# Node products widened to the full 128-row contraction, an earlier start for the table product, and a new order of picks in the max pass

A Trainium2 kernel in raw Bass, reviewed for correctness before it was run.

## The reference

~~~python
import numpy as np
import jax
import jax.numpy as jnp
def _softmax(x, axis=-1):
    return jax.nn.softmax(x, axis=axis)
def _gelu(x):
    return jax.nn.gelu(x, approximate=True)
def _silu(x):
    return jax.nn.silu(x)
def _sigmoid(x):
    return jax.nn.sigmoid(x)
def _layernorm(x, axis=-1, eps=1e-05):
    m = jnp.mean(x, axis=axis, keepdims=True)
    v = jnp.var(x, axis=axis, keepdims=True)
    return (x - m) / jnp.sqrt(v + eps)
def _scatter_add(tgt, idx, src, axis=0):
    return tgt.at[idx].add(src)
def _segment_sum(src, seg, n):
    return jax.ops.segment_sum(src, seg, n)
kernel_name = 'mk_gnn_preln_d2_gnn_r8_315edd'
def setup_inputs(seed: int=0):
    np.random.seed(seed)
    _w = jnp.asarray
    def _rec_inputs():
        import jax
        import jax.numpy as jnp
        _gk = jax.random.key(seed)
        x = 0.0001712 + 1 * jax.random.normal(jax.random.fold_in(_gk, 1), (12500, 16), jnp.float32)
        _s = jax.random.randint(jax.random.fold_in(_gk, 2), (200000,), 0, 12500, jnp.int32)
        _d = jax.random.randint(jax.random.fold_in(_gk, 3), (200000,), 0, 12500, jnp.int32)
        _loop = jnp.arange(12500, dtype=jnp.int32)
        src = jnp.concatenate([_s, _d, _loop])
        dst = jnp.concatenate([_d, _s, _loop])
        _o = jnp.argsort(dst, stable=True)
        src = src[_o]
        dst = dst[_o]
        edge_attr_8 = 0.000714719 + 1.00021 * jax.random.normal(jax.random.fold_in(_gk, 12), (412500, 8), jnp.float32)
        edge_weight1 = jax.random.uniform(jax.random.fold_in(_gk, 14), (412500, 1), jnp.float32, 0.0, 1)
        return (x, src, dst, edge_attr_8, edge_weight1)
    x, src, dst, edge_attr_8, edge_weight1 = _rec_inputs()
    def _L0_gnn_setup():
        import jax, jax.numpy as jnp
        import numpy as np
        N_NODES = 6250
        N_EDGES = 50000
        D = 16
        E_FEAT = 8
        N_LAYERS = 3
        BN_EPS = 1e-05
        def _nnconv(x, src, dst, edge_attr, ew, eb, rw, rb):
            W = (edge_attr @ ew + eb).reshape(edge_attr.shape[0], x.shape[1], rw.shape[1])
            xj = x[src]
            msg = jnp.einsum('ei,eio->eo', xj, W)
            agg = jax.ops.segment_sum(msg, dst, num_segments=x.shape[0])
            return agg + x @ rw + rb
        def _batchnorm(x, gamma, beta):
            mean = jnp.mean(x, axis=0)
            var = jnp.mean(jnp.square(x - mean), axis=0)
            return (x - mean) * jax.lax.rsqrt(var + BN_EPS) * gamma + beta
        key = jax.random.key(seed)
        ks = jax.random.split(key, 12)
        x = jax.random.normal(ks[0], (N_NODES, D), dtype=jnp.float32)
        edge_index = jax.random.randint(ks[1], (2, N_EDGES), 0, N_NODES, dtype=jnp.int64)
        edge_attr = jax.random.normal(ks[2], (N_EDGES, E_FEAT), dtype=jnp.float32)
        s = 0.1
        edge_w = jax.random.normal(ks[3], (N_LAYERS, E_FEAT, D * D), dtype=jnp.float32) * s
        edge_b = jax.random.normal(ks[4], (N_LAYERS, D * D), dtype=jnp.float32) * s
        root_w = jax.random.normal(ks[5], (N_LAYERS, D, D), dtype=jnp.float32) * s
        root_b = jax.random.normal(ks[6], (N_LAYERS, D), dtype=jnp.float32) * s
        bn_gamma = jnp.ones((N_LAYERS - 1, D), dtype=jnp.float32)
        bn_beta = jnp.zeros((N_LAYERS - 1, D), dtype=jnp.float32)
        pred_w = jax.random.normal(ks[7], (D, D), dtype=jnp.float32) * s
        pred_b = jax.random.normal(ks[8], (D,), dtype=jnp.float32) * s
        return {'x': x, 'edge_index': edge_index, 'edge_attr': edge_attr, 'edge_w': edge_w, 'edge_b': edge_b, 'root_w': root_w, 'root_b': root_b, 'bn_gamma': bn_gamma, 'bn_beta': bn_beta, 'pred_w': pred_w, 'pred_b': pred_b}
    _L0_gnn_all = _L0_gnn_setup()
    _L0_gnn_in = {k: v for k, v in _L0_gnn_all.items() if k in ('edge_w', 'edge_b', 'root_w', 'root_b', 'bn_gamma', 'bn_beta', 'pred_w', 'pred_b')}
    del _L0_gnn_all
    def _L1_gnn_setup():
        import jax, jax.numpy as jnp
        import numpy as np
        N_NODES = 25000
        N_RAND_EDGES = 800000
        D = 16
        key = jax.random.key(seed)
        k1, k2, k3, k4, k5, k6 = jax.random.split(key, 6)
        inputs = jax.random.normal(k1, (N_NODES, D), dtype=jnp.float32)
        src_r = jax.random.randint(k2, (N_RAND_EDGES,), 0, N_NODES, dtype=jnp.int32)
        dst_r = jax.random.randint(k3, (N_RAND_EDGES,), 0, N_NODES, dtype=jnp.int32)
        loop = jnp.arange(N_NODES, dtype=jnp.int32)
        src = jnp.concatenate([src_r, loop])
        dst = jnp.concatenate([dst_r, loop])
        E = src.shape[0]
        timestamp = jax.random.uniform(k4, (E, 1), dtype=jnp.float32)
        W = jax.random.normal(k5, (D, D), dtype=jnp.float32) * (1.0 / np.sqrt(D))
        b = jax.random.normal(k6, (D,), dtype=jnp.float32) * 0.01
        return {'inputs': inputs, 'timestamp': timestamp, 'W': W, 'b': b, 'src': src, 'dst': dst}
    _L1_gnn_all = _L1_gnn_setup()
    _L1_gnn_in = {k: v for k, v in _L1_gnn_all.items() if k in ('W', 'b')}
    del _L1_gnn_all
    return {'x': x, 'src': src, 'dst': dst, 'edge_attr_8': edge_attr_8, 'edge_weight1': edge_weight1, 'L0_gnn_edge_w': _L0_gnn_in['edge_w'], 'L0_gnn_edge_b': _L0_gnn_in['edge_b'], 'L0_gnn_root_w': _L0_gnn_in['root_w'], 'L0_gnn_root_b': _L0_gnn_in['root_b'], 'L0_gnn_bn_gamma': _L0_gnn_in['bn_gamma'], 'L0_gnn_bn_beta': _L0_gnn_in['bn_beta'], 'L0_gnn_pred_w': _L0_gnn_in['pred_w'], 'L0_gnn_pred_b': _L0_gnn_in['pred_b'], 'L1_gnn_W': _L1_gnn_in['W'], 'L1_gnn_b': _L1_gnn_in['b']}
def reference(x, src, dst, edge_attr_8, edge_weight1, L0_gnn_edge_w, L0_gnn_edge_b, L0_gnn_root_w, L0_gnn_root_b, L0_gnn_bn_gamma, L0_gnn_bn_beta, L0_gnn_pred_w, L0_gnn_pred_b, L1_gnn_W, L1_gnn_b):
    import jax
    import jax.numpy as jnp
    def _L0_gnn_ref(x, edge_index, edge_attr, edge_w, edge_b, root_w, root_b, bn_gamma, bn_beta, pred_w, pred_b):
        import jax, jax.numpy as jnp
        import numpy as np
        N_NODES = 6250
        N_EDGES = 50000
        D = 16
        E_FEAT = 8
        N_LAYERS = 3
        BN_EPS = 1e-05
        def _nnconv(x, src, dst, edge_attr, ew, eb, rw, rb):
            W = (edge_attr @ ew + eb).reshape(edge_attr.shape[0], x.shape[1], rw.shape[1])
            xj = x[src]
            msg = jnp.einsum('ei,eio->eo', xj, W)
            agg = jax.ops.segment_sum(msg, dst, num_segments=x.shape[0])
            return agg + x @ rw + rb
        def _batchnorm(x, gamma, beta):
            mean = jnp.mean(x, axis=0)
            var = jnp.mean(jnp.square(x - mean), axis=0)
            return (x - mean) * jax.lax.rsqrt(var + BN_EPS) * gamma + beta
        src, dst = (edge_index[0], edge_index[1])
        h = x
        for i in range(N_LAYERS - 1):
            h = _nnconv(h, src, dst, edge_attr, edge_w[i], edge_b[i], root_w[i], root_b[i])
            h = _batchnorm(h, bn_gamma[i], bn_beta[i])
            h = jax.nn.relu(h)
        h = _nnconv(h, src, dst, edge_attr, edge_w[-1], edge_b[-1], root_w[-1], root_b[-1])
        h = jax.nn.relu(h)
        return h @ pred_w + pred_b
    def _L1_gnn_ref(inputs, timestamp, W, b, src, dst):
        import jax, jax.numpy as jnp
        import numpy as np
        N_NODES = 25000
        N_RAND_EDGES = 800000
        D = 16
        msg = inputs[src] * timestamp
        h = jax.ops.segment_max(msg, dst, num_segments=inputs.shape[0])
        return h @ W.T + b
    edge_index = jnp.stack([src, dst])
    h = jnp.maximum(_layernorm(x, axis=-1), 0.0)
    x = x + _L0_gnn_ref(h, edge_index, edge_attr_8, L0_gnn_edge_w, L0_gnn_edge_b, L0_gnn_root_w, L0_gnn_root_b, L0_gnn_bn_gamma, L0_gnn_bn_beta, L0_gnn_pred_w, L0_gnn_pred_b)
    h = jnp.maximum(_layernorm(x, axis=-1), 0.0)
    x = x + _L1_gnn_ref(h, edge_weight1, L1_gnn_W, L1_gnn_b, src, dst)
    return x
_drawn_inputs = setup_inputs
def setup_inputs(seed=0):
    import zlib
    import numpy as np
    out = dict(_drawn_inputs(seed))
    spreads = {'L0_gnn_bn_gamma': (1.0, 0.2), 'L0_gnn_bn_beta': (0.0, 0.1)}
    factors = {'L0_gnn_root_b': 7.875, 'L1_gnn_b': 8.0}
    for name, (base, spread) in spreads.items():
        noise = np.random.default_rng([zlib.crc32(name.encode()), seed]).standard_normal(out[name].shape)
        drawn = base * np.exp(spread * noise) if base else spread * noise
        out[name] = jnp.asarray(drawn.astype(out[name].dtype))
    for name, factor in factors.items():
        out[name] = (out[name] * factor).astype(out[name].dtype)
    return out
~~~

## The kernel before

This version passed the check below.

Parts that the change does not touch are left out, as marked.

~~~python
import numpy as np
import concourse.bass as bass
from concourse import mybir
from contextlib import ExitStack
F32, BF16, F16, I32 = mybir.dt.float32, mybir.dt.bfloat16, mybir.dt.float16, mybir.dt.int32
F32R = mybir.dt.float32r
ALU = mybir.AluOpType
ACT = mybir.ActivationFunctionType
AX = mybir.AxisListType
P = 128
N, D, EF, E, LAYERS = 12500, 16, 8, 412500, 3
FB = EF + 1
ROW = FB * D
ZONES = 4
NEAR = 25
NB = ZONES * NEAR
LANES = N // NB
DIGITS = P - LANES
NPAD = NB * P
T = 26
CHUNKS = 124
STREAM = T * CHUNKS
EPAD = P * STREAM
SLOTS = 2
GB = 5
GROUPS = NB // GB
CW = ROW + D
PER_BANK = 512 // CW
TP_CONV, TP_MAX = 11, 12
TP_KEYS = max(TP_CONV, TP_MAX)
TH = -(-TP_CONV // 2)
LOTS = ((0, TH), (TH, TP_CONV))
PAIR = 2
PIECES = [[(k, min(PAIR, b - a - k)) for k in range(0, b - a, PAIR)] for a, b in LOTS]
TILES = 3
DEEP = PAIR * D
LOT = TILES * DEEP
BANKS = 4
HEAD = 4
ROW_SLOTS = 5
W0, W1, W2 = 104, 64, 62
KEY_LOADS = 3
LOOK = 2 * GB
LOOKS = NB // LOOK
FOUND = GB * W2
PE_EDGES = TP_KEYS * P
FAR = 2.0 ** 90
BIG = 1.5e38
ROUND = 1.5 * 2.0 ** 23
LN_EPS = BN_EPS = 1e-5
# ... lines 51 to 57 left out
def build(nc, io):
    ctx = ExitStack()
    def sb(name, shape, dt=F32):
        return ctx.enter_context(nc.sbuf_tensor(name, shape, dt))
    def sem(name):
        return Count(ctx.enter_context(nc.semaphore(name)))
    def slots(make, name, *a):
        return [make(f"{name}{s}", *a) for s in range(SLOTS)]
    with ctx:
        conv_table = nc.dram_tensor("conv_table", (NPAD, ROW), F32, kind="Internal").ap()
        max_table = nc.dram_tensor("max_table", (NPAD, D), F32, kind="Internal").ap()
        scanned = nc.dram_tensor("scanned", (EPAD, D), F32, kind="Internal").ap()
        key_rows = nc.dram_tensor("key_rows", (1 + DIGITS, CHUNKS, PE_EDGES), F16, kind="Internal").ap()
# ... lines 71 to 73 left out
        scanned_rows = scanned.rearrange("(p t) c -> p (t c)", p=P)
        src = sb("src", [P, STREAM], I32)
        same = sb("same", [P, STREAM], BF16)
        same_first = sb("same_first", [P, CHUNKS])
        x = sb("x_res", [P, NB, D])
        h = sb("h", [P, NB, D])
        agg = sb("agg", [P, NB, D])
        root = sb("root", [P, NB, D])
        tmp = sb("tmp", [P, NB, D])
        ident = sb("ident", [P, P])
        ones = sb("ones", [P, P])
        lanes = sb("lanes", [P, P])
        conv_w = sb("conv_w", [GB * D + 1, GB * CW])
        lin_w = sb("lin_w", [GB * D + 1, 2, GB * D])
        gamma = sb("gamma", [P, LAYERS - 1, D])
        beta = sb("beta", [P, LAYERS - 1, D])
        ends_i = sb("ends_i", [P, NB], I32)
        rank = sb("rank", [P, 3, NB])
        rank_i = sb("rank_i", [P, NB], I32)
        node_id = sb("node_id", [P, NB])
        row_first = sb("row_first", [W0, 1])
        row_level = sb("row_level", [W0, LOOKS])
        digits = [sb(f"digits{k}", [W0, W1 + 1], BF16) for k in range(2)]
        edge_w = sb("edge_w", [LOT, PAIR * ROW])
        stat = sb("stat", [P, NB])
        stat2 = sb("stat2", [P, NB])
# ... lines 100 to 112 left out
        carry_hi = sb("carry_hi", [P, NB, D])
        idx = slots(sb, "idx", [P, T], I32)
        G = slots(sb, "gathered", [P, T, ROW])
        attr_pair = sb("attr_pair", [P, SLOTS * T * EF])
        attr = [attr_pair[:, s * T * EF:(s + 1) * T * EF].rearrange("p (t f) -> p t f", f=EF) for s in range(SLOTS)]
        attr1 = [attr_pair[:, s * T:(s + 1) * T] for s in range(SLOTS)]
        pe_attr = slots(sb, "pe_attr", [P, TP_CONV, FB])
        msg_flat = sb("msg", [P, 448])
        msg = msg_flat[:, 0:D * T].rearrange("p (d t) -> p d t", t=T)
        flags = slots(sb, "flags", [P, D, T], BF16)
        run_pair = sb("run_pair", [P, SLOTS, T, D])
        run = [run_pair[:, s, :, :] for s in range(SLOTS)]
        parts = [sb(f"part{k}", [P, ZONES * NEAR, D], F32R) for k in range(2)]
        zone_lane = sb("zone_lane", [P, ZONES])
        hot_line = sb("hot_line", [P, 2])
        key_pair = sb("key_pair", [P, SLOTS, PE_EDGES], F16)
        keys = [key_pair[:, s, :] for s in range(SLOTS)]
        apart = slots(sb, "apart", [P, PE_EDGES], F16)
        hot_key = slots(sb, "hot_key", [P, ZONES, PE_EDGES], F32R)
        xe = slots(sb, "xe", [P, 2 * LOT])
        xeT = sb("xeT", [LOT, P])
        dst = G[1][:, :, :].rearrange("p t c -> p (t c)")[:, 0:STREAM].bitcast(I32)
        pe_src, pe_tmp = (t[0:CHUNKS, :, :].rearrange("p b d -> p (b d)")[:, 0:PE_EDGES].bitcast(I32)
                          for t in (agg, tmp))
        hs = slots(sb, "hs", [P, GB * D + 1])
        hT = slots(sb, "hT", [GB * D + 1, P])
        rows = slots(sb, "rows", [P, GB, ROW])
        g_rows = G[1][:, 0:3 * GB, :]
        row_slots = rows + [g_rows[:, k * GB:(k + 1) * GB, :] for k in range(3)]
        g_words = [g[:, :, :].rearrange("p t c -> p (t c)").bitcast(I32) for g in G]
        run_words = run_pair[:, :, :, :].rearrange("p s t d -> p (s t d)").bitcast(I32)
        found_places = [g_words[0][:, k * FOUND:(k + 1) * FOUND] for k in range(12)]
        found_places += [run_words[:, k * FOUND:(k + 1) * FOUND] for k in range(2)]
        found_places += [msg_flat[:, 0:FOUND].bitcast(I32), g_words[1][:, STREAM:STREAM + FOUND]]
        TAIL = len(found_places)
        found_places += [g_words[1][:, STREAM - k * FOUND:STREAM - (k - 1) * FOUND] for k in range(1, 4)]
        found = [found_places[g % len(found_places)].rearrange("p (b w) -> p b w", w=W2) for g in range(GROUPS)]
        look_flat = key_pair[:, :, :].rearrange("p s e -> p (s e)").bitcast(I32)
# ... lines 151 to 154 left out
        pT = [ctx.enter_context(nc.psum_tensor(f"pT{s}", [P, 512], F32)) for s in range(SLOTS)]
        pY = [ctx.enter_context(nc.psum_tensor(f"pY{s}", [P, 3, 512], F32)) for s in range(SLOTS)]
        pE = [pY[0][:, 0, 0:PAIR * ROW], pY[0][:, 1, 0:PAIR * ROW], pT[0][:, P:P + PAIR * ROW]]
        pA = pT[1]
        pG = [b[:, 0:NEAR * D] for b in (pY[0][:, 2, :], pY[1][:, 0, :], pY[1][:, 1, :], pY[1][:, 2, :])]
        s_first = sem("s_first")
        s_x = sem("s_x")
        s_dst = sem("s_dst")
        s_in = sem("s_in")
        s_w = sem("s_w")
        s_init = sem("s_init")
        s_free = slots(sem, "s_free")
        s_idx = slots(sem, "s_idx")
        s_run = slots(sem, "s_run")
        s_scan = slots(sem, "s_scan")
        s_flags = slots(sem, "s_flags")
# ... lines 171 to 212 left out
        first_loads = [(row_first, io["row_first"]), (rows_two, io["pieces"]), (counting, io["counting"]),
                       (node_id, io["node_id"])]
        node_loads = [(x, io["x"]), (ident, io["ident"]), (conv_w, io["conv_w"][0]), (root, io["digit_rows"])]
        dst_loads = [(dst, io["dst"])]
        loads = [(pe_src, io["pe_src"]), (src, io["src"]), (lanes, io["lanes"]),
                 (ones, io["real"]), (lin_w, io["lin_w"]), (gamma, io["gamma"]), (beta, io["beta"]),
                 (edge_i, io["borders"]), (zone_lane, io["zone_lane"]), (hot_line, io["hot_line"]),
                 (row_i, io["borders_row"]), (edge_w, io["edge_w"][0])]
        def sync_start(e):
            for lot, s in ((first_loads, s_first), (node_loads, s_x), (dst_loads, s_dst), (loads, s_in)):
                for tile, ap in lot:
                    e.dma_start(tile[tuple(slice(None) for _ in tile.shape)], ap).then_inc(s.sem, 16)
        on("sync")(sync_start)
        bump(s_in, 16 * len(loads))
        IN_ALL = s_in.n
        FIRST_ALL = bump(s_first, 16 * len(first_loads))
        NODE_ALL = bump(s_x, 16 * len(node_loads))
        DST_ALL = bump(s_dst, 16 * len(dst_loads))
        def step(e, ins):
            ins.then_inc(s_step.sem, 1)
            s_step.n += 1
            e.wait_ge(s_step.sem, s_step.n)
        def tt(e, out, a, b, op):
            return e.tensor_tensor(out, a, b, op)
        INIT_ALL = 2 + 4 * SLOTS
        def vector_start(e):
            for s in range(SLOTS):
                e.memset(hs[s][:, :], 1.0).then_inc(s_init.sem, 1)
                e.memset(scan[s][:, :, :], 0.0).then_inc(s_init.sem, 1)
                e.memset(pe_attr[s][:, :, :], 1.0).then_inc(s_init.sem, 1)
                e.memset(xe[s][:, :], 0.0).then_inc(s_init.sem, 1)
                e.sem_inc(s_free[s].sem, 1)
            e.memset(carry[:, D:D + 1], 1.0).then_inc(s_init.sem, 1)
            e.wait_ge(s_first.sem, FIRST_ALL)
            e.wait_ge(s_init.sem, INIT_ALL - 1)
        def vector_parts(e):
            e.wait_ge(s_x.sem, NODE_ALL)
            step(e, e.memset(parts[1][:, :, :].bitcast(F32), 0.0))
            step(e, e.tensor_copy(parts[0][:, :, :], root[:, :, :]))
        def whole_parts(e, out, of, by, middle):
# ... lines 253 to 255 left out
        def vector_same(e):
# ... lines 257 to 260 left out
            step(e, e.tensor_copy(same_first[:, :], firsts))
            e.memset(firsts, 0.0).then_inc(s_init.sem, 1)
        def vector_masks(e):
            e.wait_ge(s_in.sem, IN_ALL)
# ... lines 265 to 339 left out
                step(e, e.reciprocal(stat2[:, :], stat[:, :]))
                step(e, tt(e, tmp[:, :, :], h[:, :, :], spread(stat2[:, :]), ALU.mult))
                step(e, e.tensor_scalar(h[:, :, :], tmp[:, :, :], 0.0, None, ALU.max))
            on("vector")(vec)
            def act(e):
                e.wait_ge(s_v.sem, v0)
                e.activation(stat[:, :], stat2[:, :], ACT.Sqrt).then_inc(s_a.sem, 1)
            on("scalar")(act)
            publish_h()
        def publish_h():
            bump(s_v)
            on("vector")(lambda e: e.memset(sink[:, :], 0.0).then_inc(s_v.sem, 1))
        def node_product(weights, width, evacuate, wait_weights=None):
            v_ready = s_v.n
            b = {k: [c.n for c in cs] for k, cs in
                 dict(hs=s_hs, tr=s_tr, hT=s_hT, mm=s_mm, rows=s_rows).items()}
            per_bank = 512 // width if width * GB > 512 else GB
            pieces = [(k, min(per_bank, GB - k)) for k in range(0, GB, per_bank)]
            it = GROUPS // SLOTS
            def act_stage(e, i, s):
                hf = h[:, :, :].rearrange("p b d -> p (b d)")
                e.copy(hs[s][:, 0:GB * D], hf[:, bass.ds((i * SLOTS + s) * GB * D, GB * D)]
                       ).then_inc(s_hs[s].sem, 1)
            def act_pair(e, i, more):
                for s in range(SLOTS):
                    gate(e, "act", s_tr[s], i + (b["tr"][s] + 1))
                    if more:
                        act_stage(e, i + 1, s)
                    gate(e, "act", s_mm[s], i + b["mm"][s])
                    e.copy(hT[s][:, :], pT[s][0:GB * D + 1, 0:P]).then_inc(s_hT[s].sem, 1)
            def act(e):
                e.wait_ge(s_v.sem, v_ready)
                for s in range(SLOTS):
                    e.wait_ge(s_tr[s].sem, b["tr"][s])
                    act_stage(e, 0, s)
                with e.Fori(0, it - 1) as i:
                    act_pair(e, i, True)
                act_pair(e, it - 1, False)
            on("scalar")(act)
            def pe_turn(e, i, s):
                gate(e, "pe", s_hs[s], i + (b["hs"][s] + 1))
                e.transpose(pT[s][0:GB * D + 1, 0:P], hs[s][:, :], ident[:, :]).then_inc(s_tr[s].sem, 1)
            def pe_pair(e, i, more):
                for s in range(SLOTS):
                    gate(e, "pe", s_hT[s], i + (b["hT"][s] + 1))
                    if more:
                        pe_turn(e, i + 1, s)
                    gate(e, "pe", s_rows[s], i + b["rows"][s])
                    for n, (k, m) in enumerate(pieces):
                        ins = e.matmul(pY[s][:, n, 0:m * width], hT[s][:, :],
                                       weights[:, k * width:(k + m) * width], start=True, stop=True)
                    ins.then_inc(s_mm[s].sem, 1)
            def pe(e):
                if wait_weights is not None:
                    e.wait_ge(wait_weights[0].sem, wait_weights[1])
                for s in range(SLOTS):
                    pe_turn(e, 0, s)
                with e.Fori(0, it - 1) as i:
                    pe_pair(e, i, True)
                pe_pair(e, it - 1, False)
            on("tensor")(pe)
            evacuate(pieces, it, b)
            for cs in (s_hs, s_tr, s_hT, s_mm, s_rows):
                for c in cs:
                    bump(c, it)
        def table_product(wait_weights):
            def evacuate(pieces, it, b):
                stored = [sem(f"s_store{len(programs['sync'])}_{r}") for r in range(ROW_SLOTS)]
                flat = root[:, :, :].rearrange("p b d -> p (b d)")
                def vec(e):
                    for g in range(GROUPS):
                        s, r = g % SLOTS, g % ROW_SLOTS
                        gate(e, "dve", s_mm[s], g // SLOTS + b["mm"][s] + 1)
                        if g >= ROW_SLOTS:
                            gate(e, "dve", stored[r], g // ROW_SLOTS * 16)
                        for n, (k, m) in enumerate(pieces):
                            ps = pY[s][:, n, 0:m * CW].rearrange("p (b c) -> p b c", c=CW)
                            e.tensor_copy(row_slots[r][:, k:k + m, :], ps[:, :, 0:ROW])
                            ins = e.tensor_copy(flat[:, g * (GB * D) + k * D:g * (GB * D) + (k + m) * D].rearrange(
                                "p (b d) -> p b d", d=D), ps[:, :, ROW:CW])
                        ins.then_inc(s_rows[s].sem, 1)
                on("vector")(vec)
                def sp(e):
                    for g in range(GROUPS):
                        s, r = g % SLOTS, g % ROW_SLOTS
                        gate(e, "sp", s_rows[s], g // SLOTS + b["rows"][s] + 1)
                        e.dma_start(conv_rows[:, g * GB:(g + 1) * GB, :], row_slots[r][:, :, :]
                                    ).then_inc(stored[r].sem, 16)
                    for r in range(ROW_SLOTS):
                        e.wait_ge(stored[r].sem, 16 * len(range(r, GROUPS, ROW_SLOTS)))
                    e.sem_inc(s_tab.sem, 1)
                on("sync")(sp)
                bump(s_tab)
            node_product(conv_w, CW, evacuate, wait_weights)
        def residual_product(weights):
            def evacuate(pieces, it, b):
                (k, m), = pieces
                flat = x[:, :, :].rearrange("p b d -> p (b d)")
                def vec(e):
                    with e.Fori(0, it) as i:
                        for s in range(SLOTS):
                            gate(e, "dve", s_mm[s], i + b["mm"][s] + 1)
                            there = flat[:, bass.ds((i * SLOTS + s) * GB * D, GB * D)]
                            e.tensor_tensor(there, there, pY[s][:, 0, 0:GB * D], ALU.add).then_inc(s_rows[s].sem, 1)
                on("vector")(vec)
            node_product(weights, D, evacuate)
        def pool_gather(name, table, width, steps, iters, ready):
            got = slots(sem, f"s_got_{name}")
            b_idx = [c.n for c in s_idx]
            def pool(e):
                for c, v in ready:
                    e.wait_ge(c.sem, v)
                with e.Fori(0, iters) as i:
                    for s in range(SLOTS):
                        gate(e, "pool", s_idx[s], i + (b_idx[s] + 1))
                        for t in range(steps):
                            e.indirect_dma_start(
                                out=G[s][:, t, 0:width], out_offset=None, in_=table[:, :],
                                in_offset=bass.IndirectOffsetOnAxis(ap=idx[s][:, t:t + 1], axis=0)
                            ).then_inc(got[s].sem, 16)
# ... lines 460 to 462 left out
            return got
        def node_gather(name, indices, table, width, ready, vec_group):
            b_free = [c.n for c in s_free]
            iters = GROUPS // SLOTS
# ... lines 467 to 531 left out
        def edges(name, table, width, attr_dram, attr_width, ready, is_max, v_parts, keyed):
# ... lines 533 to 641 left out
            def act_turn(e, c, half):
# ... lines 643 to 645 left out
                gate(e, "act", s_prod, number(c) * (2 * TILES) + (TILES * half + b_prod))
                e.copy(xeT[:, :], pT[0][0:LOT, 0:P]).then_inc(s_xeT.sem, 1)
            def act_factors(e, c):
                i, s = c
                gate(e, "act", loaded, i * 16 + 16)
                if is_max:
                    gate(e, "act", s_multiplied, number(c) + b_mul)
                    e.copy(pA[:, 0:T], attr1[s]).then_inc(s_factors.sem, 1)
                else:
                    gate(e, "act", s_multiplied, number(c) * 2 + (b_mul - 1))
                    e.copy(pe_attr[s][:, :, 0:EF], attr[s][:, tg:T, :]).then_inc(s_pe_factors.sem, 1)
                    gate(e, "act", s_multiplied, number(c) * 2 + b_mul)
                    e.copy(pA[:, 0:tg * EF], attr[s][:, 0:tg, :].rearrange("p t f -> p (t f)")
# ... lines 659 to 664 left out
            def act_store(e, c):
                i, s = c
                gate(e, "act", s_scan[s], i + (b_scan[s] + 1))
                gate(e, "act", s_runfree, i + b_rf)
                e.copy(run[s][:, :, :], scan[s][:, :, :].rearrange("p d t -> p t d")).then_inc(s_run[s].sem, 1)
            def act_body(e, c, c1, c3):
                act_turn(e, c1, 0)
# ... lines 672 to 681 left out
            def act(e):
                e.wait_ge(s_init.sem, INIT_ALL + is_max)
                act_body(e, None, (0, 0), (1, 0))
                act_body(e, (0, 0), (0, 1), (1, 1))
# ... lines 686 to 698 left out
            MARKS = 3 if is_max else 4
# ... lines 700 to 712 left out
            def body(e, c, c1, c2, got):
# ... lines 714 to 721 left out
                def need(k):
                    gate(e, "dve", s_step, n * MARKS + (base[0] + k))
                def next_picks(*js):
                    for j in js:
                        if c1 is not None and j < tp:
                            pick(e, c1, j)
                def head_picks(*js):
                    for j in js:
                        if c2 is not None:
                            pick(e, c2, j)
                def pool_columns_read():
                    if c2 is not None:
                        indices(e, (i + 1, s))
                def first_row():
                    by, join = (ALU.add, ALU.max) if is_max else (ALU.mult, ALU.add)
                    return mark(e.scalar_tensor_tensor(msg[:, :, 0], scan[1 - s][:, :, T - 1],
                                                       same_first[:, bass.ds(n, 1)], msg[:, :, 0], by, join))
                def flat(t):
                    return t[:, :, :].rearrange("p d t -> p (d t)")
                def rows_of(a, b):
                    return msg[:, :, a:b].rearrange("p d t -> p t d")
                gate(e, "dve", s_factors, n + (b_fac + 1))
                gate(e, "dve", got[s], i * (16 * tg) + 16 * tg)
                if is_max:
                    by = pA[:, 0:T].unsqueeze(2).to_broadcast([P, T, D])
                    m_g = mark(tt(e, rows_of(0, tg), g[:, 0:tg, 0:D], by[:, 0:tg, :], ALU.mult))
                    next_picks(2)
                    need(m_g)
                    pool_columns_read()
                    next_picks(3, 4)
                    gate(e, "dve", s_pick, n * tp + (tp + b_pick))
                    m_p = mark(tt(e, rows_of(tg, T), xe[s][:, 0:tp * D].rearrange("p (t d) -> p t d", d=D),
                                  by[:, tg:T, :], ALU.mult))
                    next_picks(5)
                    need(m_p)
                    e.sem_inc(s_multiplied.sem, 1)
                else:
                    g4 = g[:, :, :].rearrange("p t (d f) -> p t d f", f=FB)
                    factors = pA[:, 0:tg * EF].rearrange("p (t f) -> p t f", f=EF)
                    def total(a, b):
                        return mark(e.tensor_reduce(
                            rows_of(a, b), g[:, a:b, :].rearrange("p t (d f) -> p t d f", f=FB), AX.X, ALU.add))
                    m_g = mark(tt(e, g4[:, 0:tg, :, 0:EF], g4[:, 0:tg, :, 0:EF],
                                  factors.unsqueeze(2).to_broadcast([P, tg, D, EF]), ALU.mult))
                    next_picks(2)
                    need(m_g)
                    m_tg = total(0, tg)
                    next_picks(3)
                    need(m_tg)
                    pool_columns_read()
                    next_picks(4)
                    lot_product(e, c, 1)
                    next_picks(5)
                    gate(e, "dve", s_multiplied, n * 2 + (b_mul + 2))
                    m_tp = total(tg, T)
                    need(m_tp)
                e.sem_inc(s_free[s].sem, 1)
                m_f = first_row()
                next_picks(6)
                need(m_f)
                gate(e, "dve", s_flags[s], i + (b_flags[s] + 1))
                gate(e, "dve", s_run[s], i + b_run[s])
                e.tensor_tensor_scan(flat(scan[s]), flat(flags[s]), flat(msg), 0.0,
                                     ALU.add if is_max else ALU.mult,
                                     ALU.max if is_max else ALU.add).then_inc(s_scan[s].sem, 1)
                next_picks(7, 8, 9)
                if not is_max and c1 is not None:
                    lot_product(e, c1, 0)
                next_picks(*range(10, tp))
                head_picks(0, 1)
                gate(e, "dve", s_scan[s], i + (b_scan[s] + 1))
                assert marks[0] == MARKS
            got = pool_gather(name, table, width, tg, iters, ready)
            def indices(e, c):
                i, s = c
                return e.tensor_scalar(idx[s][:, 0:tg], src[:, bass.ds(number(c) * T, tg)],
                                       0.0, None, ALU.add).then_inc(s_idx[s].sem, 1)
            def vec(e):
# ... lines 800 to 803 left out
                for j in range(tp):
                    pick(e, (0, 0), j)
                    if j == 9 and not is_max:
                        lot_product(e, first, 0)
                for j in range(2):
# ... lines 809 to 837 left out
        def hand_over_vec():
            v = bump(s_v)
            on("vector")(lambda e: e.memset(sink[:, :], 0.0).then_inc(s_v.sem, 1))
            return v
        def last_of(e, level, width, cols):
            r = rank[:, level, cols]
            step(e, e.tensor_scalar(r, r, -1.0, 0.0, ALU.add, ALU.max))
# ... lines 845 to 916 left out
        def look_ends(groups):
# ... lines 918 to 926 left out
            on("vector")(vec)
        def nodes(name, is_max, normed=False):
            run_last = run[(CHUNKS - 1) % SLOTS]
            run_v = s_run[(CHUNKS - 1) % SLOTS].n
# ... lines 931 to 956 left out
            def pe(e):
                e.wait_ge(s_v.sem, v0 + 1)
                e.transpose(pT[0][0:D, 0:P], state[:, :], ident[:, :]).then_inc(s_p.sem, 1)
                e.wait_ge(s_v.sem, v0 + 2)
                e.transpose(pT[1][:, 0:D], carry_row[:, :], ident[0:D, 0:D]).then_inc(s_p.sem, 1)
                e.wait_ge(s_v.sem, v0 + 3)
                for s in range(SLOTS):
# ... lines 964 to 1013 left out
            on("vector")(vec_all)
        def batch_norm(layer):
            p0, v0, a0 = s_p.n, s_v.n, s_a.n
            bump(s_p, 2)
# ... lines 1018 to 1022 left out
            def vec(e):
# ... lines 1024 to 1031 left out
                e.wait_ge(s_p.sem, p0 + 2)
                e.tensor_scalar(bn[:, 1, :], pT[0][:, 0:D], 1.0 / N, BN_EPS, ALU.mult, ALU.add
                                ).then_inc(s_v.sem, 1)
                e.wait_ge(s_a.sem, a0 + 1)
                step(e, e.reciprocal(bn[:, 3, :], bn[:, 2, :]))
                step(e, tt(e, bn[:, 3, :], bn[:, 3, :], gamma[:, layer, :], ALU.mult))
                step(e, tt(e, tmp[:, :, :], agg[:, :, :], over_blocks(bn[:, 3, :]), ALU.mult))
                step(e, tt(e, tmp[:, :, :], tmp[:, :, :], over_blocks(beta[:, layer, :]), ALU.add))
                step(e, e.tensor_scalar(h[:, :, :], tmp[:, :, :], 0.0, None, ALU.max))
            on("vector")(vec)
            def pe(e):
                for k in range(2):
                    e.wait_ge(s_v.sem, v0 + 1 + k)
                    e.matmul(pT[0][:, 0:D], ones[:, :], bn[:, 0, :], start=True, stop=True
                             ).then_inc(s_p.sem, 1)
            on("tensor")(pe)
            def act(e):
                e.wait_ge(s_v.sem, v0 + 3)
                e.activation(bn[:, 2, :], bn[:, 1, :], ACT.Sqrt).then_inc(s_a.sem, 1)
            on("scalar")(act)
            publish_h()
        on("vector")(look_digits)
        look_gathers()
        look_group(0, 1)
        on("vector")(vector_parts)
        norm_relu()
        for layer in range(LAYERS):
            if layer == 0:
                look_group(2)
            v_parts = parts_of_h()
            if layer == 0:
                on("vector")(vector_same)
                on("vector")(lambda e: e.sem_inc(s_cleared.sem, 1))
                look_group(*range(3, LOOKS))
                masks_and_keys()
                look_ends(range(0, 8))
                keyed, second_keys = first_keys("conv0")
            table_product((s_w, s_w.n) if layer else (s_x, NODE_ALL))
            if layer == 0:
                look_ends(range(8, GROUPS))
                second_keys()
                first_hots(keyed, TP_CONV)
            edges(f"conv{layer}", conv_table, ROW, io["attr"], EF, [(s_tab, s_tab.n)], False,
                  v_parts, keyed)
            if layer < LAYERS - 1:
                def load_w(e, prod=s_prod.n, nxt=layer + 1):
                    e.wait_ge(s_prod.sem, prod)
                    e.dma_start(conv_w[:, :], io["conv_w"][nxt]).then_inc(s_w.sem, 16)
                    e.dma_start(edge_w[:, :], io["edge_w"][nxt]).then_inc(s_w.sem, 16)
                on("sync")(load_w)
                bump(s_w, 32)
            keyed, second_keys = first_keys(f"after{layer}")
            second_keys()
            nodes(f"end{layer}", False, layer < LAYERS - 1)
            first_hots(keyed, TP_CONV if layer < LAYERS - 1 else TP_MAX)
            if layer < LAYERS - 1:
                batch_norm(layer)
            else:
                def last_relu(e):
                    step(e, e.tensor_scalar(h[:, :, :], agg[:, :, :], 0.0, None, ALU.max))
                on("vector")(last_relu)
                publish_h()
        residual_product(lin_w[:, 0, :])
        all_rows = [c.n for c in s_rows]
        def order_x(e):
# ... lines 1097 to 1103 left out
        def store_h(e):
            e.wait_ge(s_v.sem, h_ready)
            e.dma_start(max_table.rearrange("(p b) c -> p b c", p=P), h[:, :, :]).then_inc(max_stored.sem, 16)
        on("sync")(store_h)
# ... lines 1108 to 1114 left out
        publish_h()
        residual_product(lin_w[:, 1, :])
        done = [c.n for c in s_rows]
        def write_out(e):
# ... lines 1119 to 1122 left out
        on("sync")(write_out)
        block = ctx.enter_context(nc.Block())
        def attach(decorate, name):
            @decorate
            def _(e):
                for f in programs[name]:
                    f(e)
        attach(block.sync, "sync")
        attach(block.gpsimd, "gpsimd")
        attach(block.scalar, "scalar")
        attach(block.vector, "vector")
        attach(block.tensor, "tensor")
def kernel(**inputs):
    import concourse.bacc as _bacc
    from concourse.bass_utils import run_bass_kernel_spmd as _run
    def streams(a, fill):
        a = np.asarray(a).reshape(E, -1)
        out = np.full((EPAD, a.shape[1]), fill, a.dtype)
        out[:E] = a
        return out.reshape(P, -1)
    def diagonal(n, blocks, width, bias):
        out = np.zeros((n * D + 1, n * width), np.float32)
        for b in range(n):
            out[b * D:(b + 1) * D, b * width:(b + 1) * width] = blocks
            out[n * D, b * width:(b + 1) * width] = bias
        return out
    f = {k: np.asarray(v) for k, v in inputs.items()}
    dst = streams(f["dst"], NPAD - 1)
    first, last = dst[:, 0], dst[:, -1]
    none = np.full(1, -1, dst.dtype)
    prev_last, prev_first = np.concatenate([none, last[:-1]]), np.concatenate([none, first[:-1]])
    next_first = np.concatenate([first[1:], none])
    x = np.zeros((NPAD, D), np.float32)
    x[:N] = f["x"]
    conv_w, edge_w = [], []
    for layer in range(LAYERS):
        ew = f["L0_gnn_edge_w"][layer].reshape(EF, D, D).transpose(1, 2, 0)
        eb = f["L0_gnn_edge_b"][layer].reshape(D, D, 1)
        rows = np.concatenate([ew, eb], axis=2).reshape(D, ROW)
        block = np.concatenate([rows, f["L0_gnn_root_w"][layer]], axis=1)
        bias = np.concatenate([np.zeros(ROW, np.float32), f["L0_gnn_root_b"][layer]])
        conv_w.append(diagonal(GB, block, CW, bias))
        edge_w.append(np.tile(diagonal(PAIR, block[:, :ROW], ROW, bias[:ROW])[:-1], (TILES, 1)))
    lin_w = np.stack([diagonal(GB, f["L0_gnn_pred_w"], D, f["L0_gnn_pred_b"]),
                      diagonal(GB, f["L1_gnn_W"].T, D, f["L1_gnn_b"])], axis=1)
    order = np.arange(P)
    real = order < LANES
    near = np.arange(NEAR)
    digit_rows = np.zeros((P, ZONES, NEAR, D), np.float32)
    for k, digit in enumerate((near % ZONES, near // ZONES % ZONES, near // ZONES ** 2)):
        digit_rows[LANES + k] = -(digit == np.arange(ZONES)[:, None])[:, :, None].astype(np.float32)
    digit_rows = digit_rows.reshape(P, NB, D)
    pieces = dst.reshape(-1)[::W2].reshape(W0, W1)
    arrays = {
        "src": streams(f["src"], 0), "dst": dst, "attr": streams(f["edge_attr_8"], 0),
        "weight": streams(f["edge_weight1"], 0),
        "x": x.reshape(P, NB, D),
        "ident": np.eye(P, dtype=np.float32),
        "node_id": np.arange(NPAD, dtype=np.float32).reshape(P, NB),
        "row_first": np.concatenate([np.zeros(1, dst.dtype), dst.reshape(-1)[W1 * W2::W1 * W2]]
                                    ).astype(np.float32)[:, None],
        "pieces": np.concatenate([pieces, np.concatenate([np.zeros((1, W1), pieces.dtype), pieces[:-1]])], axis=1),
        "counting": np.broadcast_to((NB * order + np.arange(LOOK)[:, None]).reshape(-1).astype(np.float32),
                                    (W0, LOOK * P)),
        "edge_w": np.stack(edge_w),
        "zone_lane": -(np.where(real, ZONES * order, 0)[:, None] + np.arange(ZONES)).astype(np.float32),
        "hot_line": np.where(real[:, None], [[-1.0, 1.0]], [[FAR, 0.0]]).astype(np.float32),
        "digit_rows": digit_rows,
        "pe_src": streams(f["src"], 0).reshape(P, CHUNKS, T)[:, :, T - TP_KEYS:].transpose(1, 2, 0).reshape(
            CHUNKS, PE_EDGES),
        "lanes": np.broadcast_to(order.astype(np.float32), (P, P)),
        "real": np.broadcast_to(real.astype(np.float32)[:, None], (P, P)),
        "lin_w": lin_w, "conv_w": np.stack(conv_w),
        "gamma": np.broadcast_to(f["L0_gnn_bn_gamma"], (P, LAYERS - 1, D)),
        "beta": np.broadcast_to(f["L0_gnn_bn_beta"], (P, LAYERS - 1, D)),
# ... lines 1198 to 1202 left out
    io = {k[3:]: nc.dram_tensor(k, v.shape, mybir.dt.from_np(v.dtype), kind="ExternalInput").ap()
          for k, v in arrays.items()}
    io["out"] = nc.dram_tensor("out", (P, NB, D), F32, kind="ExternalOutput").ap()
# ... lines 1206 to 1209 left out
~~~

## The change

The node products now run on square operands. `hs`, `hT`, `conv_w` and `lin_w` are padded from 81 to 128 with zeros, so transpose, copy and matmul all use the whole array. In layers 1 and 2 the table product starts once `h` is published and no longer waits for the split of `h` into `parts`. In the max pass, picks 5 and 6 move behind the scan, so the scan, and the store that depends on it, start earlier.

~~~diff
--- before.py
+++ after.py
@@ -82,10 +82,10 @@
         tmp = sb("tmp", [P, NB, D])
         ident = sb("ident", [P, P])
         ones = sb("ones", [P, P])
         lanes = sb("lanes", [P, P])
-        conv_w = sb("conv_w", [GB * D + 1, GB * CW])
-        lin_w = sb("lin_w", [GB * D + 1, 2, GB * D])
+        conv_w = sb("conv_w", [P, GB * CW])
+        lin_w = sb("lin_w", [P, 2, GB * D])
         gamma = sb("gamma", [P, LAYERS - 1, D])
         beta = sb("beta", [P, LAYERS - 1, D])
         ends_i = sb("ends_i", [P, NB], I32)
         rank = sb("rank", [P, 3, NB])
@@ -133,10 +133,10 @@
         xeT = sb("xeT", [LOT, P])
         dst = G[1][:, :, :].rearrange("p t c -> p (t c)")[:, 0:STREAM].bitcast(I32)
         pe_src, pe_tmp = (t[0:CHUNKS, :, :].rearrange("p b d -> p (b d)")[:, 0:PE_EDGES].bitcast(I32)
                           for t in (agg, tmp))
-        hs = slots(sb, "hs", [P, GB * D + 1])
-        hT = slots(sb, "hT", [GB * D + 1, P])
+        hs = slots(sb, "hs", [P, P])
+        hT = slots(sb, "hT", [P, P])
         rows = slots(sb, "rows", [P, GB, ROW])
         g_rows = G[1][:, 0:3 * GB, :]
         row_slots = rows + [g_rows[:, k * GB:(k + 1) * GB, :] for k in range(3)]
         g_words = [g[:, :, :].rearrange("p t c -> p (t c)").bitcast(I32) for g in G]
@@ -233,12 +233,13 @@
             s_step.n += 1
             e.wait_ge(s_step.sem, s_step.n)
         def tt(e, out, a, b, op):
             return e.tensor_tensor(out, a, b, op)
-        INIT_ALL = 2 + 4 * SLOTS
+        INIT_ALL = 2 + 5 * SLOTS
         def vector_start(e):
             for s in range(SLOTS):
-                e.memset(hs[s][:, :], 1.0).then_inc(s_init.sem, 1)
+                e.memset(hs[s][:, 0:GB * D + 1], 1.0).then_inc(s_init.sem, 1)
+                e.memset(hs[s][:, GB * D + 1:P], 0.0).then_inc(s_init.sem, 1)
                 e.memset(scan[s][:, :, :], 0.0).then_inc(s_init.sem, 1)
                 e.memset(pe_attr[s][:, :, :], 1.0).then_inc(s_init.sem, 1)
                 e.memset(xe[s][:, :], 0.0).then_inc(s_init.sem, 1)
                 e.sem_inc(s_free[s].sem, 1)
@@ -348,10 +349,10 @@
             publish_h()
         def publish_h():
             bump(s_v)
             on("vector")(lambda e: e.memset(sink[:, :], 0.0).then_inc(s_v.sem, 1))
-        def node_product(weights, width, evacuate, wait_weights=None):
-            v_ready = s_v.n
+        def node_product(weights, width, evacuate, wait_weights=None, h_ready=None):
+            v_ready = s_v.n if h_ready is None else h_ready
             b = {k: [c.n for c in cs] for k, cs in
                  dict(hs=s_hs, tr=s_tr, hT=s_hT, mm=s_mm, rows=s_rows).items()}
             per_bank = 512 // width if width * GB > 512 else GB
             pieces = [(k, min(per_bank, GB - k)) for k in range(0, GB, per_bank)]
@@ -365,9 +366,9 @@
                     gate(e, "act", s_tr[s], i + (b["tr"][s] + 1))
                     if more:
                         act_stage(e, i + 1, s)
                     gate(e, "act", s_mm[s], i + b["mm"][s])
-                    e.copy(hT[s][:, :], pT[s][0:GB * D + 1, 0:P]).then_inc(s_hT[s].sem, 1)
+                    e.copy(hT[s][:, :], pT[s][:, 0:P]).then_inc(s_hT[s].sem, 1)
             def act(e):
                 e.wait_ge(s_v.sem, v_ready)
                 for s in range(SLOTS):
                     e.wait_ge(s_tr[s].sem, b["tr"][s])
@@ -377,9 +378,9 @@
                 act_pair(e, it - 1, False)
             on("scalar")(act)
             def pe_turn(e, i, s):
                 gate(e, "pe", s_hs[s], i + (b["hs"][s] + 1))
-                e.transpose(pT[s][0:GB * D + 1, 0:P], hs[s][:, :], ident[:, :]).then_inc(s_tr[s].sem, 1)
+                e.transpose(pT[s][:, 0:P], hs[s][:, :], ident[:, :]).then_inc(s_tr[s].sem, 1)
             def pe_pair(e, i, more):
                 for s in range(SLOTS):
                     gate(e, "pe", s_hT[s], i + (b["hT"][s] + 1))
                     if more:
@@ -401,9 +402,9 @@
             evacuate(pieces, it, b)
             for cs in (s_hs, s_tr, s_hT, s_mm, s_rows):
                 for c in cs:
                     bump(c, it)
-        def table_product(wait_weights):
+        def table_product(wait_weights, h_ready):
             def evacuate(pieces, it, b):
                 stored = [sem(f"s_store{len(programs['sync'])}_{r}") for r in range(ROW_SLOTS)]
                 flat = root[:, :, :].rearrange("p b d -> p (b d)")
                 def vec(e):
@@ -429,9 +430,9 @@
                         e.wait_ge(stored[r].sem, 16 * len(range(r, GROUPS, ROW_SLOTS)))
                     e.sem_inc(s_tab.sem, 1)
                 on("sync")(sp)
                 bump(s_tab)
-            node_product(conv_w, CW, evacuate, wait_weights)
+            node_product(conv_w, CW, evacuate, wait_weights, h_ready)
         def residual_product(weights):
             def evacuate(pieces, it, b):
                 (k, m), = pieces
                 flat = x[:, :, :].rearrange("p b d -> p (b d)")
@@ -747,13 +748,13 @@
                     m_g = mark(tt(e, rows_of(0, tg), g[:, 0:tg, 0:D], by[:, 0:tg, :], ALU.mult))
                     next_picks(2)
                     need(m_g)
                     pool_columns_read()
-                    next_picks(3, 4)
+                    next_picks(3)
                     gate(e, "dve", s_pick, n * tp + (tp + b_pick))
                     m_p = mark(tt(e, rows_of(tg, T), xe[s][:, 0:tp * D].rearrange("p (t d) -> p t d", d=D),
                                   by[:, tg:T, :], ALU.mult))
-                    next_picks(5)
+                    next_picks(4)
                     need(m_p)
                     e.sem_inc(s_multiplied.sem, 1)
                 else:
                     g4 = g[:, :, :].rearrange("p t (d f) -> p t d f", f=FB)
@@ -776,15 +777,18 @@
                     m_tp = total(tg, T)
                     need(m_tp)
                 e.sem_inc(s_free[s].sem, 1)
                 m_f = first_row()
-                next_picks(6)
+                if not is_max:
+                    next_picks(6)
                 need(m_f)
                 gate(e, "dve", s_flags[s], i + (b_flags[s] + 1))
                 gate(e, "dve", s_run[s], i + b_run[s])
                 e.tensor_tensor_scan(flat(scan[s]), flat(flags[s]), flat(msg), 0.0,
                                      ALU.add if is_max else ALU.mult,
                                      ALU.max if is_max else ALU.add).then_inc(s_scan[s].sem, 1)
+                if is_max:
+                    next_picks(5, 6)
                 next_picks(7, 8, 9)
                 if not is_max and c1 is not None:
                     lot_product(e, c1, 0)
                 next_picks(*range(10, tp))
@@ -1057,17 +1061,18 @@
         norm_relu()
         for layer in range(LAYERS):
             if layer == 0:
                 look_group(2)
+            h_ready = s_v.n if layer else None
             v_parts = parts_of_h()
             if layer == 0:
                 on("vector")(vector_same)
                 on("vector")(lambda e: e.sem_inc(s_cleared.sem, 1))
                 look_group(*range(3, LOOKS))
                 masks_and_keys()
                 look_ends(range(0, 8))
                 keyed, second_keys = first_keys("conv0")
-            table_product((s_w, s_w.n) if layer else (s_x, NODE_ALL))
+            table_product((s_w, s_w.n) if layer else (s_x, NODE_ALL), h_ready)
             if layer == 0:
                 look_ends(range(8, GROUPS))
                 second_keys()
                 first_hots(keyed, TP_CONV)
@@ -1139,10 +1144,10 @@
         a = np.asarray(a).reshape(E, -1)
         out = np.full((EPAD, a.shape[1]), fill, a.dtype)
         out[:E] = a
         return out.reshape(P, -1)
-    def diagonal(n, blocks, width, bias):
-        out = np.zeros((n * D + 1, n * width), np.float32)
+    def diagonal(n, blocks, width, bias, deep=P):
+        out = np.zeros((deep, n * width), np.float32)
         for b in range(n):
             out[b * D:(b + 1) * D, b * width:(b + 1) * width] = blocks
             out[n * D, b * width:(b + 1) * width] = bias
         return out
@@ -1161,9 +1166,9 @@
         rows = np.concatenate([ew, eb], axis=2).reshape(D, ROW)
         block = np.concatenate([rows, f["L0_gnn_root_w"][layer]], axis=1)
         bias = np.concatenate([np.zeros(ROW, np.float32), f["L0_gnn_root_b"][layer]])
         conv_w.append(diagonal(GB, block, CW, bias))
-        edge_w.append(np.tile(diagonal(PAIR, block[:, :ROW], ROW, bias[:ROW])[:-1], (TILES, 1)))
+        edge_w.append(np.tile(diagonal(PAIR, block[:, :ROW], ROW, bias[:ROW], DEEP + 1)[:-1], (TILES, 1)))
     lin_w = np.stack([diagonal(GB, f["L0_gnn_pred_w"], D, f["L0_gnn_pred_b"]),
                       diagonal(GB, f["L1_gnn_W"].T, D, f["L1_gnn_b"])], axis=1)
     order = np.arange(P)
     real = order < LANES
~~~

## The check

The check is the build for the chip, then a run in the instruction-level simulator with its race detector on. The run must end, and the outputs must be finite and agree with the reference within bounds. The ways it can end:

A. it passes
B. a data race: two accesses to the same memory (SBUF, PSUM or DRAM) that nothing orders, a PSUM bank conflict among them
C. a semaphore race: a wait that different increments can meet, or an increment or clear that is not ordered with a wait and can change what the wait sees
D. deadlock or hang: instructions wait on each other for ever, whether the build finds the cycle, the simulator stops, or the run times out
E. NaN or inf turns up in an output or on the way
F. wrong values: finite, but they differ from the reference by more than the check allows
G. a read of memory that was never written or still holds another tile's data, or an access out of bounds
H. the build refuses the kernel: no space, an operand or instruction that the hardware rules do not allow, or a check of the builder such as low-precision accumulation
I. the chip stops the program with an error

## The review, before the run

**Early start of the table product (least trusted).** `h_ready = s_v.n if layer else None` is read before `parts_of_h()`. ACT may therefore read `h` into `hs` while the vector engine is still splitting it.
- The value is right: for layers 1 and 2 the last bump is `publish_h()` at the end of `batch_norm`. It comes after the `step` that writes `h`, and `step` waits for completion.
- The body of `parts_of_h` is not shown. The overlap is safe if it only reads `h` and writes `parts`, which its name and its returned `v_parts` suggest. A write to `h` would be a race.
- PE reads `parts` only in `edges`, which receives `v_parts` as its own argument.
- The earlier transposes write `pT`. The last vector read there is `pT[0][:, 0:D]` in `batch_norm`, before `h` exists. The chain is vector, `s_v`, ACT, `s_hs`, PE.
- `pY` was last used by the previous edge pass and perhaps `nodes`, both upstream of the same publish. Vector evacuation still follows the split in program order.
- Layer 0, where lookups are interleaved, passes `None` and keeps the old wait.

**Init counts.** Each slot now has five memsets, so 10, plus `carry` gives 11 = `INIT_ALL - 1`. The `firsts` memset makes 12 = `INIT_ALL`. Waits written through the constant move with it.

**Padding values.** Columns 0..80 of `hs` are set to 1.0 and 81..127 to 0.0. ACT later writes only 0..79, so column 80 stays the bias one. The zero columns are ordered before PE by the `s_init` wait, then `s_v` and `s_hs`. The transpose fills all 128 partitions of `pT[s][:, 0:P]`, so the full copy to `hT` reads no stale bytes. Rows 81..127 of the weights are host zeros and add exactly zero.

**Shapes.** `diagonal` gives (128, 800) for `conv_w` and (128, 80) twice for `lin_w`; these match the tiles. `edge_w` passes `DEEP + 1` = 33 rows, the bias goes to row 32 and `[:-1]` drops it. 32 × 3 = 96 = `LOT`. Matmul widths stay at 480 or less.

**PSUM.** The transpose now also touches quadrant 3 of `pT`. The Trainium skill's PSUM page says a starting matmul clears accumulate bits over the bank in every quadrant written. `pA` and `pE` share these banks, but their users are in other phases, ordered already for partitions 0..80. No open group spans the table product.

**Weight reload.** `load_w` writes 128 rows of `conv_w` after `s_prod`, well after the table matmuls. PE waits for `s_w` before the next use.

**Pick order in the max pass.** With `tp` = 12, the body issues 2, 3, 4, then after the scan 5, 6, 7, 8, 9, 10, 11. Picks 0 and 1 come from `head_picks`. Each appears once and in order, so `s_pick` counts hold. The conv path still issues 6 in its old place.
- The `s_pick` wait for chunk n needs only picks issued in earlier bodies.
- `xe[1-s]` was last read by `m_p` of the body before; its head picks already follow `need(m_p)`.
- `need(m_f)` still separates `first_row` from the scan, and `MARKS` stays 3.

**Deadlock.** The scan waits for flags of n and the store of n-2. With four `pG` banks, tile 11 of the next chunk needs pick 7 released. That pick already came after the scan, so the scan could not have depended on a whole finished next chunk. A finer gate in unseen ACT code, on tile 9 or 10, could close a cycle.

**Space.** `hs` grows by 47 × 4 × 2 = 376 bytes per partition; the other widenings are in partitions, which the allocator reserves anyway. Visible tiles come to about 195 KB, counting `scan`, against roughly 213 KB usable. The hidden tiles appear to be small.

Chances: A 86%, B 5%, C 1%, D 2%, E 0.5%, F 2%, G 1%, H 2%, I 0.5%.
Forecast: A

## The result

The version passed the check. It also gave the right result on a Trainium2 chip.

## Which parts matter

Each of these was run through the same check:

- the change without its part at lines 86 to 138 (from `conv_w = sb("conv_w", [GB * D + 1, GB * CW])`) of the kernel before: was refused by the build ("AssertionError: in_.size() = 102400, out.size() = 64800 in_.shape = (128, 800), out.shape = (81, 800) /   line 1135, in build: attach(block.sync, "sync") /   line 1131, in attach: @decorate")

## Why

The change has three parts. Together they pass the simulator and give the right result on the chip. Only one piece was taken out and run without: the tile shapes, which belong to the padding.

**Padding to 128.** The tiles and the host arrays must widen together. Without the tile part the build refused, because `in_.shape = (128, 800)` met `out.shape = (81, 800)`. That is the load of `conv_w`, now built with `deep=P`.

The values hold because both factors of every added product are zero. `e.memset(hs[s][:, GB * D + 1:P], 0.0)` clears columns 81 to 127. ACT writes only `hs[s][:, 0:GB * D]`, which is columns 0 to 79, so column 80 keeps its 1.0 and still meets the bias at row `n * D` = 80. The transpose now fills `pT[s][:, 0:P]` before `e.copy(hT[s][:, :], pT[s][:, 0:P])` reads it. Zero weights alone would not be enough, since a NaN in an unwritten column times zero is NaN (not run).

`edge_w` needs its own depth. `DEEP + 1` gives 33 rows, `[:-1]` drops the bias, and three copies give 96 = `LOT`. With the default depth there would be 381 rows, and the same kind of size assertion would be expected (not run).

**Init count.** Five memsets for each of two slots plus `carry` give 11, which is `INIT_ALL - 1`. The memset of `firsts` makes 12. With the old constant the waits would ask for two increments too few and could pass before the last memsets finished (not run).

**Early start of the table product.** For layers 1 and 2, `h_ready` is taken before `parts_of_h()`. The last shown publish before that is at the end of `batch_norm`. There `step(e, e.tensor_scalar(h[:, :, :], ...))` waits for its own completion, and only then does the publishing memset raise `s_v`. ACT waits for that value, so it reads a finished `h`.

After that, `s_hs` orders ACT's copy before PE's transpose, `s_tr` orders the transpose before the copy to `hT`, and `s_hT` orders that copy before the matmul. Vector evacuation follows the split of `h` in the vector queue. `h_ready` taken before the publish would have let ACT read the old `h` (not run). The body of `parts_of_h` is not printed: that it runs in the vector queue is inferred, and that it leaves `h` alone rests on the passing race detector.

**Picks in the max pass.** With 12 picks per chunk, a body now issues 2, 3, 4, then the scan, then 5 to 11, then picks 0 and 1 of the chunk after next. Each appears once and in the same order. The wait `n * tp + (tp + b_pick)` asks for all picks of chunk n. The last of those are issued in the body before (for the first chunk, ahead of all bodies), so they stand earlier in the vector queue than the wait. Just before the wait, the queue holds four picks of chunk n+1, where it held five.

The scan now comes before picks 5 and 6 of the next chunk. It waits for `s_flags[s]` and `s_run[s]`. A cycle would need the producer of one of these to wait, directly or through others, for pick 5 or 6 of the next chunk. The run ended, so no such cycle closed; the printed lines do not show every gate of the producers.

**What is not settled.** No run isolates the early start, the new pick order or the memset of the padding. Their safety rests on the code above and on the whole version passing.

## On a chip

This version also gave the right result on a Trainium2 chip, so the question a simulator pass leaves open is answered for the run reported. A single right result does not rule out a fault that depends on timing. The change lets ACT read `h` while `parts_of_h` is still splitting it, and no semaphore orders the two; that overlap is harmless as long as the split only reads `h`, which the printed lines do not show, and nothing shown measures it over many runs.

## The review in hindsight

The forecast of A was right. A central step is the trace of `h_ready`: "the last bump is `publish_h()` at the end of `batch_norm`. It comes after the `step` that writes `h`". That shows that the lowered wait still covers the write of `h`, and the review said openly that the rest depends on `parts_of_h` only reading `h`.

The padding check also went as far as it had to. It followed column 80, the zero columns, the full transpose and the host zeros as one chain, and it worked out the 33-row case of `edge_w`. The tile and host shapes it matched are the pair that the build refused when split.

The deadlock paragraph is the weakest. Its step about tile 11 and pick 7 assumes how the four banks are released, which the printed lines do not spell out. It named tiles 9 and 10 as the open place and kept 2% for it, which is fair.

## What to carry to other kernels

When an operand is padded to a full contraction, follow the pad through every stage: host array, tile shape, first write, transpose, copy and product. Here, leaving the tiles narrow while the host arrays grew was refused by the build at the load. When a wait is lowered to an earlier value, find the increment that meets it and check that the write it stands for has completed by then, and that whatever now overlaps neither writes what the early work reads nor touches what it writes; in PSUM, two engines on one bank and quadrant collide even if both only read. When work is moved across a blocking instruction in one queue, list the order again, recount each semaphore and ask whether the blocked instruction's producers need the moved work.
